# A change to a kernel

A Trainium2 kernel in raw Bass. Each change is traced through the code before it is run; then its result is given, and at the end why.

## The inputs

The reference program's inputs, by name, type and shape:

~~~text
x: float32 [16, 256, 256]
ctx_1024: float32 [16, 256, 256]
mask_BxSxS2_fk0: float32 [16, 256, 256]
L0_xattn_Wq: float32 [256, 256]
L0_xattn_bq: float32 [256]
L0_xattn_Wk: float32 [256, 256]
L0_xattn_bk: float32 [256]
L0_xattn_Wv: float32 [256, 256]
L0_xattn_bv: float32 [256]
L0_xattn_Wo: float32 [256, 256]
L0_xattn_bo: float32 [256]
L0_xattn_Wg: float32 [256, 256]
L0_xattn_bg: float32 [256]
L0_xattn_W1: float32 [1024, 256]
L0_xattn_b1: float32 [1024]
L0_xattn_W2: float32 [256, 1024]
L0_xattn_b2: float32 [256]
L0_xattn_g1: float32 [256]
L0_xattn_be1: float32 [256]
L0_xattn_g2: float32 [256]
L0_xattn_be2: float32 [256]
L1_xattn_ln1_s: float32 [256]
L1_xattn_ln1_b: float32 [256]
L1_xattn_sa_wq: float32 [256, 256]
L1_xattn_sa_wk: float32 [256, 256]
L1_xattn_sa_wv: float32 [256, 256]
L1_xattn_sa_wo: float32 [256, 256]
L1_xattn_ln2_s: float32 [256]
L1_xattn_ln2_b: float32 [256]
L1_xattn_ca_wq: float32 [256, 256]
L1_xattn_ca_wk: float32 [256, 256]
L1_xattn_ca_wv: float32 [256, 256]
L1_xattn_ca_wo: float32 [256, 256]
L1_xattn_ln3_s: float32 [256]
L1_xattn_ln3_b: float32 [256]
L1_xattn_mlp_w1: float32 [256, 1024]
L1_xattn_mlp_b1: float32 [1024]
L1_xattn_mlp_w2: float32 [1024, 256]
L1_xattn_mlp_b2: float32 [256]
~~~

## The kernel

This version passes the check below. Parts that the changes do not touch are left out, as marked.

~~~python
from contextlib import ExitStack
import concourse.bass as bass
from concourse import mybir
F32 = mybir.dt.float32
F32R = mybir.dt.float32r
BF16 = mybir.dt.bfloat16
ALU = mybir.AluOpType
ACT = mybir.ActivationFunctionType
AX_X = mybir.AxisListType.X
P = 128
B, S, D = 16, 256, 256
H, HD = 16, 16
FF = 1024
KC = D // P
TT = S // P
FT = FF // P
CH = 4
BLK = 32
NPASS = 3
MLP = (0, 2)
KEYED = (1, 2)
ALL = (0, 1, 2)
# ... lines 23 to 25 left out
NBLK = len(Q_PARTS)
ROWS = NBLK * HD
NSPLIT = 3
TOP = CH * NSPLIT
VW = HD + 1
HEAD = tuple(8 * (c // 2) + 2 * j + c % 2 for c in range(CH) for j in range(CH))
# ... lines 32 to 34 left out
WQ, WK, WV, WO, WG = range(5)
C_LN, C_LN2, C_BQ, C_BK, C_B1, NCOL = 0, 12, 20, 22, 24, 40
R_BV, R_BO, R_BG, R_B2, NROW = 0, 1, 2, 3, 5
UNITS = (("a", 0, (WQ, WK, WV)), ("a", 0, (WO, WG)), ("w1", 0, ()), ("w2", 0, ()),
# ... lines 39 to 53 stand in the diff
    def __init__(self, p, c, i=None):
        self.p, self.c, self.i, self.par = p, c, i, c % 2
        self.b = c if i is None else i * 2 + c
        self.first = i is None and c == 0
# ... lines 58 to 64 left out
        self.nxt2, self.nxt, self.cur = at(2), at(1), at(0)
        self.prev, self.old, self.older = at(-1), at(-2), at(-3)
# ... lines 67 to 75 left out
class Event:
    def __init__(self, sem, per=1, passes=ALL, credit=0):
        self.sem, self.per, self.passes, self.credit = sem, per, passes, credit
    def after(self, task, k=None):
        before = B * sum(q < task.p for q in self.passes)
        if task.p not in self.passes:
            return before * self.per + self.credit
        k = self.per if k is None else k
        const = (before + task.c) * self.per + k + self.credit
        return const if task.i is None else task.i * (2 * self.per) + const
class DmaEvent:
    def __init__(self, sems, dmas=1, passes=ALL, credit=0):
        self.sems, self.dmas, self.passes, self.credit = sems, dmas, passes, credit
    def of(self, task):
        return self.sems[task.par]
    def after(self, task):
        before = B * sum(q < task.p for q in self.passes)
        const = 16 * (self.dmas * ((before + task.c) // 2 + 1) + self.credit)
        return const if task.i is None else task.i * (16 * self.dmas) + const
def two_layers(nc, x, ctx, mask, wa, wm1, wm2, cols, rows, ident, out):
    with ExitStack() as es:
        def sb(name, shape, dt=F32):
            return es.enter_context(nc.sbuf_tensor(name, shape, dt))
        def sem(name):
            return es.enter_context(nc.semaphore(name))
        def ev(name, per=1, passes=ALL, credit=0):
            return Event(sem(name), per, passes, credit)
# ... lines 103 to 108 left out
        ident_sb = sb("ident_sb", [P, P])
        cols_sb = sb("cols_sb", [P, NCOL])
        rows_sb = sb("rows_sb", [P, NROW, D])
# ... lines 112 to 116 left out
        tf_a, tf_b = sb("tf_a", [P, KC, S]), sb("tf_b", [P, KC, S])
        xt_hi, xt_lo = sb("xt_hi", [P, KC, S], F32R), sb("xt_lo", [P, KC, S], F32R)
# ... lines 119 to 121 left out
        q_f, k_f = sb("q_f", [P, KC, S]), sb("k_f", [P, KC, S])
        q_part, k_part = sb("q_part", [P, 3, KC, S], BF16), sb("k_part", [P, 3, KC, S], BF16)
        q_stack, k_stack = sb("q_stack", [ROWS + TOP, 2, H, S], BF16), sb("k_stack", [ROWS + TOP, 2, H, S], BF16)
        v_sb = sb("v_sb", [P, 2, TT, H, VW])
        prob = sb("prob", [P, 4, TT, S])
        neg_max = sb("neg_max", [P, 4, TT])
        top = sb("top", [P, 2, TT, CH])
        top_part = sb("top_part", [P, 2, TT, CH, NSPLIT], BF16)
        top_rest = sb("top_rest", [P, TT, CH])
        zeros = sb("zeros", [P, TT, CH])
# ... lines 132 to 135 left out
        o_q = sb("o_q", [P, CH, S // BLK, BLK])
        rden = sb("rden", [P, CH, S // BLK])
        o_n = sb("o_n", [P, KC, S // BLK, BLK])
        o_f = sb("o_f", [P, KC, S])
        ot_hi, ot_lo = sb("ot_hi", [P, KC, S], F32R), sb("ot_lo", [P, KC, S], F32R)
# ... lines 141 to 143 left out
        x2t_hi, x2t_lo = sb("x2t_hi", [P, KC, S], F32R), sb("x2t_lo", [P, KC, S], F32R)
# ... lines 145 to 149 left out
        s_ps = es.enter_context(nc.psum_tensor("s_ps", [P, 2, 512], F32))
        t_ps = es.enter_context(nc.psum_tensor("t_ps", [P, 2, 512], F32))
        o_ps = es.enter_context(nc.psum_tensor("o_ps", [P, 512], F32))
        m_ps = es.enter_context(nc.psum_tensor("m_ps", [P, 512], F32))
        d_ps = es.enter_context(nc.psum_tensor("d_ps", [P, 2, 512], F32))
        x_mid = nc.dram_tensor("x_mid", (2, B, S, D), F32, kind="Internal").ap()
# ... lines 156 to 159 left out
        passed = sem("passed")
# ... lines 161 to 164 left out
        q_written, k_written = dev("q_written", KC), dev("k_written", KC)
        stacked, stored = dev("stacked", 2 * NBLK), dev("stored", credit=1)
        xt_mm, ct_mm, x2t_mm = ev("xt_mm"), ev("ct_mm", 1, (0,)), ev("x2t_mm", 1, MLP)
        q_mm, k_mm, v_mm = ev("q_mm"), ev("k_mm"), ev("v_mm")
        s_mm, t_mm, pv_mm = ev("s_mm", H), ev("t_mm", H, (0,)), ev("pv_mm", CH)
# ... lines 170 to 175 stand in the diff
        top_row, e_done = ev("top_row", CH, KEYED), ev("e_done", H, KEYED)
        h_done = ev("h_done", 4, MLP)
        setup, chosen, zeroed = sem("setup"), sem("chosen"), sem("zeroed")
        causal_made, unit_hi, unit_lo = sem("causal_made"), sem("unit_hi"), sem("unit_lo")
# ... lines 180 to 196 stand in the diff
            return (st.cur, h - back) if h >= back else (st.prev, h - back + H)
        def head_at(st, h, lag, passes):
            t, ht = earlier_head(st, h, lag)
            return (t, ht) if has(t, passes) else (None, 0)
        def chunk_at(st, h, back=0):
            for t, n in ((st.cur, h), (st.prev, h + H)):
                n -= (PV_LAG[t.p] if t else 0) + back
                if t and n % CH == 0 and 0 <= n < H:
                    return t, n // CH
            return None, 0
# ... lines 207 to 233 left out
        def _(sp):
# ... lines 235 to 241 left out
            def slot(st, h):
# ... lines 243 to 323 left out
                if h == 15 and has(st.old, MLP):
                    sp.wait_ge(y_done.sem, y_done.after(st.old))
                    sp.sem_inc(passed, 1)
                    dst = x_mid[0, st.old.b] if st.old.p == 0 else out[st.old.b]
# ... lines 328 to 333 left out
        def _(pe):
            mm = nc.tensor.matmul
# ... lines 336 to 342 left out
            def flip(dst, src):
                for k in range(KC):
                    for t in range(TT):
                        last = nc.tensor.transpose(dst[:, k * S + t * P:k * S + (t + 1) * P],
                                                   src[:, t, k * P:(k + 1) * P], ident_sb[:, :])
                return last
            def features(bank, w, src_hi, src_lo):
                for m in range(KC):
                    c = slice(m * P, (m + 1) * P)
                    last = product(d_ps[:, bank, m * S:(m + 1) * S],
                                   [(w_hi[:, w, k, c], w_lo[:, w, k, c], src_hi[:, k, :], src_lo[:, k, :])
                                    for k in range(KC)])
                return last
            def bank_1_free(st):
                if st.nxt:
                    pe.wait_ge(v_done.sem, v_done.after(st.nxt))
                elif has(st.old, MLP):
                    pe.wait_ge(h_done.sem, h_done.after(st.old))
                else:
                    pe.wait_ge(x2_done.sem, x2_done.after(st.old))
            def by_token(bank, sources, opens=True, closes=True):
                for t in range(TT):
                    c = slice(t * P, (t + 1) * P)
                    last = product(d_ps[:, bank, t * D:(t + 1) * D],
                                   [(a_hi[:, k, c], a_lo[:, k, c], w_hi[:, w, k, :], w_lo[:, w, k, :])
                                    for a_hi, a_lo, w in sources for k in range(KC)],
                                   opens and t == 0, closes and t == TT - 1)
                return last
            def weights(task, units):
                if task.first:
                    pe.wait_ge(unit_hi, units[task.p] + 1)
                    pe.wait_ge(unit_lo, units[task.p] + 1)
            def scores(st, h):
                t = st.cur
                if h == 0:
                    pe.wait_ge(stacked.of(t), stacked.after(t))
                before, hb = earlier_head(st, h, 2)
                if before:
# ... lines 381 to 388 stand in the diff
                before, hb = (t, h - 2) if h >= 2 else (st.prev if t is st.cur else st.old, h + H - 2)
                if before and h % 2:
                    pe.wait_ge(pt_odd.sem, pt_odd.after(before, hb // 2 + 1))
                elif before:
                    pe.wait_ge(pt_even.sem, pt_even.after(before, hb // 2 + 1))
# ... lines 394 to 399 left out
            def top_rows(st, t, c):
                pe.wait_ge(top_3.sem, top_3.after(t, c + 1))
                before = st.prev if t is st.cur else st.old
# ... lines 403 to 411 left out
            def keyed_scores(st, t, h):
# ... lines 413 to 417 left out
                before, hb = (t, h - 2) if h >= 2 else (st.prev if t is st.cur else st.old, h + H - 2)
# ... lines 419 to 424 left out
                for k in range(TT):
                    lo = P if (t.p == 1 and k) else 0
# ... lines 427 to 432 left out
            def values(st, t, c):
                if c == 0:
                    pe.wait_ge(v_done.sem, v_done.after(t))
                    before = st.prev if t is st.cur else st.old
                else:
                    before = t
# ... lines 439 to 449 left out
                if before:
                    pe.wait_ge(o_done.sem, o_done.after(before, (c - 1) % CH + 1))
                for k in range(TT):
# ... lines 453 to 469 stand in the diff
                    pe.wait_ge(x2_hat_done.sem, x2_hat_done.after(st.old))
                    if st.nxt:
                        pe.wait_ge(xt_f.sem, xt_f.after(st.nxt))
                    elif has(st.older, MLP):
                        pe.wait_ge(x2t_f.sem, x2t_f.after(st.older))
# ... lines 475 to 481 stand in the diff
                    elif st.cur:
                        pe.wait_ge(v_done.sem, v_done.after(st.cur))
                    features(1, WQ, xt_hi, xt_lo).then_inc(q_mm.sem, 1)
                kv = (ct_hi, ct_lo) if has(st.nxt, (2,)) else (xt_hi, xt_lo)
                if h == 3 and has(st.nxt):
                    if has(st.nxt, (2,)):
                        pe.wait_ge(ct_landed.of(st.nxt), ct_landed.after(st.nxt))
                    if st.cur:
                        pe.wait_ge(k_done.sem, k_done.after(st.cur))
# ... lines 491 to 496 stand in the diff
                        pe.wait_ge(x2t_f.sem, x2t_f.after(st.old))
                    else:
                        pe.wait_ge(xt_f.sem, xt_f.after(st.nxt))
                    flip(m_ps, c_in).then_inc(ct_mm.sem, 1)
                if 5 <= h <= 8 and has(st.old, MLP):
# ... lines 502 to 515 stand in the diff
                    else:
                        pe.wait_ge(h_done.sem, h_done.after(st.old, n - 1))
                    for f in range(2):
                        c = slice((2 * n + f) * P, (2 * n + f + 1) * P)
                        last = product(d_ps[:, n % 2, f * S:(f + 1) * S],
# ... lines 521 to 527 stand in the diff
                        pe.wait_ge(q_done.sem, q_done.after(st.nxt))
                    by_token(1, [(*kv, WV)]).then_inc(v_mm.sem, 1)
                if h == GATE_AT and has(st.prev, (0,)):
                    weights(st.prev, UNIT_O)
                    pe.wait_ge(ct_h.sem, ct_h.after(st.prev))
                    pe.wait_ge(ct_l.sem, ct_l.after(st.prev))
                    bank_1_free(st)
                    by_token(1, [(ct_hi, ct_lo, WG)], closes=False)
                if has(st.prev) and h == O_AT[st.prev.p]:
                    t = st.prev
                    pe.wait_ge(ot_h.sem, ot_h.after(t))
                    pe.wait_ge(ot_l.sem, ot_l.after(t))
# ... lines 540 to 543 left out
                if h in W2_AT and has(st.old, MLP):
                    part = W2_AT.index(h)
# ... lines 546 to 551 left out
                    for t, f, n in terms[part * each:(part + 1) * each]:
# ... lines 553 to 555 left out
                        last = mm(d_ps[:, 0, t * D:(t + 1) * D], lhs, rhs, start=(f == 0 and n == 0),
                                  stop=(f == FT - 1 and n == 2))
                    if part == len(W2_AT) - 1:
# ... lines 559 to 566 stand in the diff
                        pe.wait_ge(xt_f.sem, xt_f.after(st.nxt))
                    flip(m_ps, x_in[:, st.nxt2.par]).then_inc(xt_mm.sem, 1)
                t, ht = head_at(st, h, T_LAG, KEYED)
                if t:
                    keyed_scores(st, t, ht)
# ... lines 572 to 576 left out
        def _(act):
# ... lines 578 to 585 left out
            def probs(st, h):
                t = st.cur
                act.wait_ge(u_done.sem, u_done.after(t, h + 1))
                for q in range(TT):
                    last = nc.scalar.activation(prob[:, h % 4, q, :], prob[:, h % 4, q, :], ACT.Exp,
                                                bias=neg_max[:, h % 4, q:q + 1], scale=-1.0)
# ... lines 592 to 598 left out
            def top_copies(t, c):
                act.wait_ge(top_mm.sem, top_mm.after(t, c + 1))
                first = HEAD[CH * c]
# ... lines 602 to 652 stand in the diff
                    if st.old:
                        act.wait_ge(x2t_h.sem, x2t_h.after(st.old))
                        act.wait_ge(x2t_l.sem, x2t_l.after(st.old))
                        act.wait_ge(ct_l.sem, ct_l.after(st.old))
                    nc.scalar.activation(tf_b[:, :, :], m_ps[:, :].rearrange("p (k s) -> p k s", k=KC), ACT.Copy)\
                        .then_inc(ct_f.sem, 1)
                if 6 <= h <= 9 and has(st.old, MLP):
# ... lines 660 to 663 left out
                        act.wait_ge(h_l.sem, h_l.after(st.old, n - 1))
                    for f in range(2):
                        c = C_B1 + FT * MLP.index(st.old.p) + 2 * n + f
# ... lines 667 to 678 stand in the diff
                    ring_free(act, st, t, ht)
                    nc.scalar.activation(prob_t[:, ht % 8], t_ps[:, 0, :], ACT.Copy).then_inc(pt_even.sem, 1)
                if has(st.cur, (0,)):
# ... lines 682 to 684 left out
        def _(dve):
            v = nc.vector
            v.memset(o_ps[:, :], 0.0).then_inc(setup, 1)
            dve.wait_ge(const_landed, 48)
            v.tensor_scalar(cols_sb[:, C_BQ:C_BQ + KC], cols_sb[:, C_BQ:C_BQ + KC], -0.25, None, ALU.mult)\
                .then_inc(setup, 1)
            v.memset(v_sb[:, :, :, :, HD:VW], 1.0).then_inc(setup, 1)
# ... lines 692 to 699 stand in the diff
                if t.p == 2:
                    v.tensor_reduce(top[:, h // CH % 2, :, h % CH], s_ps[:, h % 2, :].rearrange("p (q k) -> p q k", q=TT),
                                    AX_X, ALU.min).then_inc(u_done.sem, 1)
                    return
                before, hb = earlier_head(st, h, 4)
# ... lines 705 to 710 left out
                dve.sem_inc(passed, 1)
                for q in range(TT):
                    n = (q + 1) * P if t.p == 1 else S
                    bias = causal[:, q, 0:n] if t.p == 1 else bias_sb[:, t.par, q, 0:n]
                    least = top[:, h // CH % 2, q, h % CH:h % CH + 1] if t.p == 1 else neg_max[:, h % 4, q:q + 1]
# ... lines 716 to 735 stand in the diff
                last.then_inc(done.sem, 1)
            def aggregate(task, st_t, mv_t, ve_t, eps, stats_done, mv_done, ve_done):
                dve.wait_ge(stats_done.sem, stats_done.after(task))
                dve.sem_inc(passed, 1)
# ... lines 740 to 742 left out
                dve.wait_ge(mv_done.sem, mv_done.after(task))
                v.tensor_scalar(ve_t[:, :], mv_t[:, :, 1], eps, None, ALU.add).then_inc(ve_done.sem, 1)
            def normalise(dst, src, mv_t, rstd_t, done):
                for t in range(TT):
# ... lines 747 to 761 stand in the diff
                                               o_q[:, 2 * g:2 * g + 2, :, 0:HD],
                                               rden[:, 2 * g:2 * g + 2].unsqueeze(3)
# ... lines 764 to 804 stand in the diff
                        dve.wait_ge(ct_stored.of(st.old), ct_stored.after(st.old))
                    v.tensor_copy(ct_hi[:, :, :], tf_b[:, :, :]).then_inc(ct_h.sem, 1)
                if 7 <= h <= 10 and has(st.old, MLP):
# ... lines 808 to 818 stand in the diff
                        dve.wait_ge(ln_mv.sem, ln_mv.after(st.nxt))
                    statistics(x_in[:, st.nxt2.par], stats, ln_stats)
                if h == 10 and has(st.nxt2):
                    if st.nxt:
# ... lines 823 to 841 stand in the diff
                if has(st.prev) and h == O_AT[st.prev.p] + 1:
                    t = st.prev
                    dve.wait_ge(proj_mm.sem, proj_mm.after(t))
# ... lines 845 to 867 left out
                if h == 15 and has(st.old, MLP):
# ... lines 869 to 872 left out
                    v.tensor_tensor(y_sb[:, :, :], d_ps[:, 0, :].rearrange("p (t d) -> p t d", t=TT),
                                    x2[:, st.old.par], ALU.add).then_inc(y_done.sem, 1)
                if has(st.cur):
                    score_guard(st, h)
                t, ht = head_at(st, h, LAG, (0,))
                if t and ht % 2:
# ... lines 879 to 885 stand in the diff
                    v.tensor_copy(xt_hi[:, :, :], tf_a[:, :, :]).then_inc(xt_h.sem, 1)
                if st.s is not None:
                    for u in UNIT_AT.get((st.s, h), ()):
# ... lines 889 to 895 left out
        def _(pool):
# ... lines 897 to 901 left out
                            pattern=[[P, TT], [-1, S]], channel_multiplier=1).then_inc(causal_made, 1)
            g.memset(later[:, :], 0.0).then_inc(causal_made, 1)
# ... lines 904 to 909 stand in the diff
            pool.wait_ge(causal_made, 6)
            def sub(dst, a, b, done):
                if b.dtype == F32R:
                    b = b.bitcast(F32)
# ... lines 914 to 931 stand in the diff
                if h == 6 and has(st.nxt):
                    pool.wait_ge(k_p2.sem, k_p2.after(st.nxt))
                    sub(k_part[:, 2], k_f[:, :, :], k_part[:, 1], k_p3.sem)
                if h == 6 and has(st.prev, (0,)):
                    pool.wait_ge(ct_h.sem, ct_h.after(st.prev))
                    sub(ct_lo[:, :, :], tf_b[:, :, :], ct_hi[:, :, :], ct_l.sem)
                if 7 <= h <= 10 and has(st.old, MLP):
                    n = h - 7
                    pool.wait_ge(h_h.sem, h_h.after(st.old, n + 1))
                    sub(h_lo[:, 2 * n:2 * n + 2, :], h_f[:, n % 2], h_hi[:, 2 * n:2 * n + 2, :], h_l.sem)
# ... lines 942 to 950 stand in the diff
                    g.tensor_tensor(x2[:, st.old.par], x2[:, st.old.par], per_token(r), ALU.add)\
                        .then_inc(x2b_done.sem, 1)
                if h == 10 and has(st.nxt2):
                    pool.wait_ge(ln_ve.sem, ln_ve.after(st.nxt2))
# ... lines 955 to 960 left out
                if st.s is not None:
                    for u in UNIT_AT.get((st.s, h), ()):
                        pool.wait_ge(unit_hi, u + 1)
                        _, place, hi, lo = unit_io(u)
# ... lines 965 to 995 left out
~~~

## The check

Each version is built for the chip and then run in the instruction-level simulator with its race detector on. The run must end, and the outputs must be finite and agree with the reference within bounds. A version can fail by a data race, a semaphore race, a deadlock, NaN or inf, wrong values, a read of memory that it has not written, or a refusal by the build. The simulator fills memory that was never written with NaN and refuses most reads of bytes that still belong to an earlier tile. The race detector takes semaphore waits and drains, with what follows from them, as order. Queue order serves between TensorE's matmuls and transposes, except in the row-tile case below; on another engine it does not order a compute instruction's write after an earlier compute instruction's read, whatever the distance. It also counts as data races, when nothing orders them, two engines on one PSUM bank and 32-partition quadrant, reads included; two matmuls from different row tiles of one tiling mode into one bank and quadrant; and two Pool instructions in which different Q7 cores both read or both write the same 16 partitions, the cores being counted from each operand's start partition. A wait on an engine's compute instruction covers its earlier compute instructions. Most reads of SBUF or PSUM bytes last written under another tensor's name are refused, padding included.

## Change 1, to the kernel above

~~~diff
--- before.py
+++ after.py
@@ -39,15 +39,17 @@
          ("a", 1, (WQ, WK, WV)), ("a", 1, (WO,)), ("w1", 1, ()), ("w2", 1, ()),
          ("a", 2, (WQ, WK, WV)), ("a", 2, (WO,)))
 LAG = 3
-T_LAG, E_LAG = 6, 7
-PV_LAG = (8, 11, 11)
-V_AT = 10
+R_LAG, T_LAG, E_LAG = 6, 7, 8
+PV_LAG = (8, 12, 12)
+V_AT = (4, 10, 10)
+NORM_AT = 10
 UNIT_AT = {(-2, 14): (0,), (-1, 13): (1,), (0, 3): (2,), (0, 12): (3,),
            (14, 12): (4,), (16, 13): (5,), (17, 9): (6,), (17, 14): (7,), (30, 12): (8,), (32, 13): (9,)}
 UNIT_LOAD_AT = {(-2, 2): 0, (-1, 0): 1, (-1, 14): 2, (0, 5): 3, (1, 0): 4, (15, 0): 5, (17, 1): 6, (17, 11): 7,
                 (18 - 1, 15): 8, (31, 0): 9}
 UNIT_QKV, UNIT_O = {0: 0, 1: 4, 2: 8}, {0: 1, 1: 5, 2: 9}
-GATE_AT, W2_AT = 12, (11, 12, 14)
+FIRST = (0,)
+GATE_AT, W2_AT = 10, (11, 12, 14)
 O_AT = (13, 14, 13)
 UNIT_W1, UNIT_W2 = {0: 2, 2: 6}, {0: 3, 2: 7}
 class Task:
@@ -170,6 +172,10 @@
         top_mm, st_mm = ev("top_mm", CH, KEYED), ev("st_mm", H, KEYED)
         proj_mm = ev("proj_mm")
         w1_mm, w2_mm = ev("w1_mm", 4, MLP), ev("w2_mm", 1, MLP)
+        ot_mm, o2t_mm = ev("ot_mm", TT, FIRST), ev("o2t_mm", 1, FIRST)
+        o_tok, rden_tok = ev("o_tok", TT, FIRST), ev("rden_tok", TT, FIRST)
+        xt_h, ct_h, x2t_h = (ev(n, 1, FIRST) for n in ("xt_h", "ct_h", "x2t_h"))
+        q_p1, k_p1 = ev("q_p1", 1, FIRST), ev("k_p1", 1, FIRST)
         xt_f, ct_f, x2t_f = ev("xt_f"), ev("ct_f", 1, (0,)), ev("x2t_f", 1, MLP)
         q_done, k_done = ev("q_done"), ev("k_done")
         p_done, pt_even = ev("p_done", H, (0,)), ev("pt_even", H // 2, (0,))
@@ -180,17 +186,20 @@
         ln_stats, ln_mv, ln_ve, x_hat = ev("ln_stats"), ev("ln_mv"), ev("ln_ve"), ev("x_hat")
         ln2_stats, ln2_mv = ev("ln2_stats", 1, MLP), ev("ln2_mv", 1, MLP)
         ln2_ve, x2_hat_done = ev("ln2_ve", 1, MLP), ev("x2_hat_done", 1, MLP)
-        xt_h, ct_h, x2t_h, ot_h = ev("xt_h"), ev("ct_h", 1, (0,)), ev("x2t_h", 1, MLP), ev("ot_h")
-        q_p1, q_p2, k_p1, k_p2 = ev("q_p1"), ev("q_p2"), ev("k_p1"), ev("k_p2")
+        ot_h = ev("ot_h")
+        q_p2, k_p2 = ev("q_p2"), ev("k_p2")
         v_done, u_done, pt_odd = ev("v_done"), ev("u_done", H), ev("pt_odd", H // 2, (0,))
         top_1, top_r, top_2, top_3 = (ev(f"top_{n}", CH, KEYED) for n in ("1", "r", "2", "3"))
-        bias_done, rden_done, o_norm = ev("bias_done", 1, (0,)), ev("rden_done"), ev("o_norm")
+        bias_done, rden_done, o_norm = ev("bias_done", 1, (0,)), ev("rden_done", 1, KEYED), ev("o_norm", 1, KEYED)
         o_done, ot_f = ev("o_done", CH), ev("ot_f")
         x2_done, h_h, y_done = ev("x2_done"), ev("h_h", 4, MLP), ev("y_done", 1, MLP, credit=1)
         ln_rstd, ln2_rstd = ev("ln_rstd"), ev("ln2_rstd", 1, MLP)
         xt_l, ct_l, x2t_l, ot_l = ev("xt_l"), ev("ct_l", 1, (0,)), ev("x2t_l", 1, MLP), ev("ot_l")
         q_r, q_p3, k_r, k_p3 = ev("q_r"), ev("q_p3"), ev("k_r"), ev("k_p3")
         res_done, x2b_done, h_l = ev("res_done", 1, (0,)), ev("x2b_done", 1, MLP), ev("h_l", 4, MLP)
+        o_t, o_sb = o_q.rearrange("p c b w -> p c (b w)"), o_n.rearrange("p k b w -> p k (b w)")
+        def head_of(task, h):
+            return HEAD[h] if task.p else h
         def has(task, passes=ALL):
             return task is not None and task.p in passes
         def earlier_head(st, h, back):
@@ -381,8 +390,8 @@
                     pe.wait_ge(u_done.sem, u_done.after(before, hb + 1))
                 for q in range(TT):
                     n = (q + 1) * P if t.p == 1 else S
-                    last = mm(s_ps[:, h % 2, q * S:q * S + n], q_stack[0:ROWS, t.par, HEAD[h], q * P:(q + 1) * P],
-                              k_stack[0:ROWS, t.par, HEAD[h], 0:n], start=True, stop=True)
+                    last = mm(s_ps[:, h % 2, q * S:q * S + n], q_stack[0:ROWS, t.par, head_of(t, h), q * P:(q + 1) * P],
+                              k_stack[0:ROWS, t.par, head_of(t, h), 0:n], start=True, stop=True)
                 last.then_inc(s_mm.sem, 1)
             def transposed_probs(t, h, st):
                 pe.wait_ge(p_done.sem, p_done.after(t, h + 1))
@@ -453,17 +462,28 @@
                     lo = P if (t.p == 1 and k) else 0
                     for j in range(CH):
                         h = CH * c + j
-                        last = mm(o_ps[32 * j:32 * j + VW, lo:S], v_sb[:, t.par, k, HEAD[h], :],
+                        last = mm(o_ps[32 * j:32 * j + VW, lo:S], v_sb[:, t.par, k, head_of(t, h), :],
                                   prob_t[:, h % 8, k * S:k * S + S - lo], start=(k == 0), stop=(k == TT - 1),
                                   tile_position=(0, 32 * j))
                 last.then_inc(pv_mm.sem, 1)
+            def head_tokens(st, q):
+                t = st.prev
+                if q == 0:
+                    pe.wait_ge(o_done.sem, o_done.after(t))
+                    pe.wait_ge(ct_f.sem, ct_f.after(t))
+                else:
+                    pe.wait_ge(o_tok.sem, o_tok.after(t, 1))
+                for c in range(CH):
+                    last = nc.tensor.transpose(m_ps[:, c * P:(c + 1) * P], o_t[:, c, q * P:(q + 1) * P],
+                                               ident_sb[:, :])
+                last.then_inc(ot_mm.sem, 1)
             def slot(st, h):
                 if has(st.cur):
                     scores(st, h)
                 t, ht = head_at(st, h, LAG, (0,))
                 if t:
                     transposed_probs(t, ht, st)
-                t, ht = head_at(st, h, CH + 1, KEYED)
+                t, ht = head_at(st, h, R_LAG, KEYED)
                 if t and ht % CH == 0:
                     top_rows(st, t, ht // CH)
                 if h == 1 and has(st.old, MLP):
@@ -475,7 +495,8 @@
                     flip(m_ps, x2_hat).then_inc(x2t_mm.sem, 1)
                 if h == 2 and has(st.nxt):
                     weights(st.nxt, UNIT_QKV)
-                    pe.wait_ge(xt_h.sem, xt_h.after(st.nxt))
+                    rounded = xt_h if st.nxt.p == 0 else xt_f
+                    pe.wait_ge(rounded.sem, rounded.after(st.nxt))
                     pe.wait_ge(xt_l.sem, xt_l.after(st.nxt))
                     if st.old:
                         pe.wait_ge(x2_done.sem, x2_done.after(st.old))
@@ -491,6 +512,9 @@
                     if st.older:
                         pe.wait_ge(y_done.sem, y_done.after(st.older))
                     features(0, WK, *kv).then_inc(k_mm.sem, 1)
+                if has(st.nxt, FIRST) and h == V_AT[0]:
+                    pe.wait_ge(q_done.sem, q_done.after(st.nxt))
+                    by_token(1, [(*kv, WV)]).then_inc(v_mm.sem, 1)
                 if h == 4 and has(st.prev, (0,)):
                     pe.wait_ge(ctx_landed.of(st.prev), ctx_landed.after(st.prev))
                     if st.old:
@@ -502,14 +526,17 @@
                     n = h - 5
                     if n == 0:
                         weights(st.old, UNIT_W1)
-                        pe.wait_ge(x2t_h.sem, x2t_h.after(st.old))
+                        rounded = x2t_h if st.old.p == 0 else x2t_f
+                        pe.wait_ge(rounded.sem, rounded.after(st.old))
                         pe.wait_ge(x2t_l.sem, x2t_l.after(st.old))
                         if st.nxt:
                             pe.wait_ge(k_done.sem, k_done.after(st.nxt))
                         else:
                             pe.wait_ge(y_done.sem, y_done.after(st.older))
                     elif n == 1:
-                        if st.nxt:
+                        if has(st.nxt, FIRST):
+                            pe.wait_ge(v_done.sem, v_done.after(st.nxt))
+                        elif st.nxt:
                             pe.wait_ge(q_done.sem, q_done.after(st.nxt))
                         else:
                             pe.wait_ge(x2_done.sem, x2_done.after(st.old))
@@ -521,7 +548,12 @@
                                        [(w1_hi[:, k, c], w1_lo[:, k, c], x2t_hi[:, k, :], x2t_lo[:, k, :])
                                         for k in range(KC)])
                     last.then_inc(w1_mm.sem, 1)
-                if h == V_AT and has(st.nxt):
+                if h in (6, 8) and has(st.prev, FIRST):
+                    head_tokens(st, (h - 6) // 2)
+                if h == 10 and has(st.prev, FIRST):
+                    pe.wait_ge(o_tok.sem, o_tok.after(st.prev))
+                    flip(m_ps, o_sb).then_inc(o2t_mm.sem, 1)
+                if has(st.nxt, KEYED) and h == V_AT[st.nxt.p]:
                     if has(st.old, MLP):
                         pe.wait_ge(h_done.sem, h_done.after(st.old))
                     else:
@@ -559,8 +591,8 @@
                         last.then_inc(w2_mm.sem, 1)
                 if h == 13 and has(st.nxt2):
                     pe.wait_ge(x_hat.sem, x_hat.after(st.nxt2))
-                    if has(st.prev, (0,)):
-                        pe.wait_ge(ct_f.sem, ct_f.after(st.prev))
+                    if has(st.prev, FIRST):
+                        pe.wait_ge(ot_f.sem, ot_f.after(st.prev))
                     elif has(st.old, MLP):
                         pe.wait_ge(x2t_f.sem, x2t_f.after(st.old))
                     elif st.nxt:
@@ -602,51 +634,66 @@
                 rows = q_stack[ROWS:ROWS + TOP, t.par, first:first + 2 * CH - 1:2, :]
                 nc.scalar.activation(rows, o_ps[ROWS:ROWS + TOP, S:2 * S].unsqueeze(1).to_broadcast([TOP, CH, S]),
                                      ACT.Copy).then_inc(top_row.sem, 1)
-            def affine(dst, col_g, col_b, done):
-                for k in range(KC):
-                    last = nc.scalar.activation(dst[:, k, :], m_ps[:, k * S:(k + 1) * S], ACT.Identity,
-                                                bias=cols_sb[:, col_b + k:col_b + k + 1],
-                                                scale=cols_sb[:, col_g + k:col_g + k + 1])
+            def affine(outs, col_g, col_b, done):
+                for out_t in outs:
+                    for k in range(KC):
+                        last = nc.scalar.activation(out_t[:, k, :], m_ps[:, k * S:(k + 1) * S], ACT.Identity,
+                                                    bias=cols_sb[:, col_b + k:col_b + k + 1],
+                                                    scale=cols_sb[:, col_g + k:col_g + k + 1])
                 last.then_inc(done.sem, 1)
             def slot(st, h):
                 t, ht = head_at(st, h, E_LAG, KEYED)
                 if t:
                     keyed_probs(st, t, ht)
-                t, ht = head_at(st, h, CH + 1, KEYED)
+                t, c = chunk_at(st, h, 1)
+                if has(t, FIRST):
+                    act.wait_ge(pv_mm.sem, pv_mm.after(t, c + 1))
+                    if c == 0 and st.prev:
+                        act.wait_ge(ot_mm.sem, ot_mm.after(st.prev))
+                    nc.scalar.activation(o_t[:, c, :], o_ps[:, 0:S], ACT.Copy).then_inc(o_done.sem, 1)
+                t, ht = head_at(st, h, R_LAG, KEYED)
                 if t and ht % CH == 0:
                     top_copies(t, ht // CH)
                 if h == 2 and has(st.old, MLP):
                     act.wait_ge(x2t_mm.sem, x2t_mm.after(st.old))
-                    if has(st.old, (0,)):
+                    if has(st.old, FIRST):
                         act.wait_ge(ct_h.sem, ct_h.after(st.old))
                         act.wait_ge(ct_l.sem, ct_l.after(st.old))
                     else:
                         act.wait_ge(x2t_l.sem, x2t_l.after(st.older if has(st.older, MLP) else Task(0, B - 1)))
                     c = C_LN2 + 4 * MLP.index(st.old.p)
-                    affine(tf_b, c, c + 2, x2t_f)
+                    affine((tf_b,) if st.old.p == 0 else (x2t_hi, tf_b), c, c + 2, x2t_f)
                 if h == 3 and has(st.nxt):
                     act.wait_ge(q_mm.sem, q_mm.after(st.nxt))
                     if st.cur:
                         act.wait_ge(q_p3.sem, q_p3.after(st.cur))
+                        if st.nxt.p:
+                            act.wait_ge(q_written.of(st.cur), q_written.after(st.cur))
+                    act.sem_inc(passed, 1)
                     if st.nxt.p == 0:
                         for m in range(KC):
                             last = nc.scalar.activation(q_f[:, m, :], d_ps[:, 1, m * S:(m + 1) * S], ACT.Identity,
                                                         bias=cols_sb[:, C_BQ + m:C_BQ + m + 1], scale=-0.25)
                     else:
-                        last = nc.scalar.activation(q_f[:, :, :], d_ps[:, 1, :].rearrange("p (m s) -> p m s", m=KC),
-                                                    ACT.Copy, scale=-0.25)
+                        for dst in (q_part[:, 0], q_f[:, :, :]):
+                            last = nc.scalar.activation(dst, d_ps[:, 1, :].rearrange("p (m s) -> p m s", m=KC),
+                                                        ACT.Copy, scale=-0.25)
                     last.then_inc(q_done.sem, 1)
                 if h == 4 and has(st.nxt):
                     act.wait_ge(k_mm.sem, k_mm.after(st.nxt))
                     if st.cur:
                         act.wait_ge(k_p3.sem, k_p3.after(st.cur))
+                        if st.nxt.p:
+                            act.wait_ge(k_written.of(st.cur), k_written.after(st.cur))
+                    act.sem_inc(passed, 1)
                     if st.nxt.p == 0:
                         for m in range(KC):
                             last = nc.scalar.activation(k_f[:, m, :], d_ps[:, 0, m * S:(m + 1) * S], ACT.Identity,
                                                         bias=cols_sb[:, C_BK + m:C_BK + m + 1])
                     else:
-                        last = nc.scalar.activation(k_f[:, :, :], d_ps[:, 0, :].rearrange("p (m s) -> p m s", m=KC),
-                                                    ACT.Copy)
+                        for dst in (k_part[:, 0], k_f[:, :, :]):
+                            last = nc.scalar.activation(dst, d_ps[:, 0, :].rearrange("p (m s) -> p m s", m=KC),
+                                                        ACT.Copy)
                     last.then_inc(k_done.sem, 1)
                 if h == 5 and has(st.prev, (0,)):
                     act.wait_ge(ct_mm.sem, ct_mm.after(st.prev))
@@ -667,12 +714,22 @@
                         last = nc.scalar.activation(h_f[:, n % 2, f, :], d_ps[:, n % 2, f * S:(f + 1) * S], ACT.Relu,
                                                     bias=cols_sb[:, c:c + 1])
                     last.then_inc(h_done.sem, 1)
+                if h == 11 and has(st.prev, FIRST):
+                    act.wait_ge(o2t_mm.sem, o2t_mm.after(st.prev))
+                    if st.nxt:
+                        act.wait_ge(xt_l.sem, xt_l.after(st.nxt))
+                    nc.scalar.activation(tf_a[:, :, :], m_ps[:, :].rearrange("p (k s) -> p k s", k=KC), ACT.Copy)\
+                        .then_inc(ot_f.sem, 1)
                 if h == 14 and has(st.nxt2):
                     act.wait_ge(xt_mm.sem, xt_mm.after(st.nxt2))
-                    if st.nxt:
+                    if has(st.prev, FIRST):
+                        act.wait_ge(ot_l.sem, ot_l.after(st.prev))
+                    elif st.nxt:
                         act.wait_ge(xt_l.sem, xt_l.after(st.nxt))
+                    if st.nxt and st.nxt2.p:
+                        act.wait_ge(v_mm.sem, v_mm.after(st.nxt))
                     c = C_LN + 4 * st.nxt2.p
-                    affine(tf_a, c, c + 2, xt_f)
+                    affine((tf_a,) if st.nxt2.p == 0 else (xt_hi, tf_a), c, c + 2, xt_f)
                 t, ht = head_at(st, h, LAG, (0,))
                 if t and ht % 2 == 0:
                     act.wait_ge(t_mm.sem, t_mm.after(t, ht + 1))
@@ -692,8 +749,6 @@
             v.tensor_copy(ident_bf[:, :], ident_sb[:, :]).then_inc(setup, 1)
             v.tensor_reduce(one_hot[ROWS:ROWS + TOP, :], ident_sb[ROWS:ROWS + TOP, ROWS:ROWS + TOP]
                             .rearrange("p (j n) -> p j n", n=NSPLIT), AX_X, ALU.add).then_inc(setup, 1)
-            v.memset(zeros[:, :, :], 0.0).then_inc(zeroed, 1)
-            dve.wait_ge(zeroed, 1)
             def score_guard(st, h):
                 t = st.cur
                 dve.wait_ge(s_mm.sem, s_mm.after(t, h + 1))
@@ -716,20 +771,6 @@
                     last = v.tensor_tensor_reduce(prob[:, h % 4, q, 0:n], s_ps[:, h % 2, q * S:q * S + n], bias,
                                                   1.0, HUGE, ALU.add, ALU.min, least)
                 last.then_inc(u_done.sem, 1)
-            def top_split(st, t, c):
-                dve.wait_ge(u_done.sem, u_done.after(t, CH * (c + 1)))
-                before, cb = (t, c - 2) if c >= 2 else (st.prev if t is st.cur else st.old, c + 2)
-                if has(before, KEYED):
-                    dve.wait_ge(top_mm.sem, top_mm.after(before, cb + 1))
-                src, part = top[:, c % 2], top_part[:, c % 2]
-                v.tensor_tensor(part[:, :, :, 0], src, zeros[:, :, :], ALU.add).then_inc(top_1.sem, 1)
-                dve.wait_ge(top_1.sem, top_1.after(t, c + 1))
-                v.tensor_tensor(top_rest[:, :, :], src, part[:, :, :, 0], ALU.subtract).then_inc(top_r.sem, 1)
-                dve.wait_ge(top_r.sem, top_r.after(t, c + 1))
-                v.tensor_tensor(part[:, :, :, 1], top_rest[:, :, :], zeros[:, :, :], ALU.add).then_inc(top_2.sem, 1)
-                dve.wait_ge(top_2.sem, top_2.after(t, c + 1))
-                v.tensor_tensor(part[:, :, :, 2], top_rest[:, :, :], part[:, :, :, 1], ALU.subtract)\
-                    .then_inc(top_3.sem, 1)
             def statistics(src, st_t, done):
                 for t in range(TT):
                     last = v.bn_stats(st_t[:, t, :], src[:, t, :])
@@ -747,15 +788,42 @@
                     last = v.tensor_scalar(dst[:, t, :], src[:, t, :], mv_t[:, t, 0:1], rstd_t[:, t:t + 1],
                                            ALU.subtract, ALU.mult)
                 last.then_inc(done.sem, 1)
+            def values_out(st):
+                dve.wait_ge(v_mm.sem, v_mm.after(st.nxt))
+                if st.prev:
+                    dve.wait_ge(pv_mm.sem, pv_mm.after(st.prev))
+                for k in range(TT):
+                    dst = v_sb[:, st.nxt.par, k, :, 0:HD]
+                    src = d_ps[:, 1, k * D:(k + 1) * D].rearrange("p (h d) -> p h d", d=HD)
+                    if st.nxt.p == 0:
+                        bv = rows_sb[:, R_BV, :].rearrange("p (h d) -> p h d", d=HD)
+                        last = v.tensor_tensor(dst, src, bv, ALU.add)
+                    else:
+                        last = v.tensor_copy(dst, src)
+                last.then_inc(v_done.sem, 1)
             def slot(st, h):
-                t, ht = head_at(st, h, CH, KEYED)
-                if t and ht % CH == 0:
-                    top_split(st, t, ht // CH)
-                if h == 9 and has(st.prev):
+                if h in (7, 9) and has(st.prev, FIRST):
+                    q = (h - 7) // 2
+                    dve.wait_ge(ot_mm.sem, ot_mm.after(st.prev, q + 1))
+                    if st.old:
+                        dve.wait_ge(o2t_mm.sem, o2t_mm.after(st.old))
+                    o = m_ps[:, :].rearrange("p (h w) -> p h w", w=32)
+                    den = rden[:, 2 * q:2 * q + 2, :].rearrange("p a h -> p (a h)")
+                    v.reciprocal(den, o[:, :, HD]).then_inc(rden_tok.sem, 1)
+                    dve.wait_ge(rden_tok.sem, rden_tok.after(st.prev, q + 1))
+                    v.tensor_tensor(o_sb[:, q, :].rearrange("p (h d) -> p h d", d=HD), o[:, :, 0:HD],
+                                    den.unsqueeze(2).to_broadcast([P, H, HD]), ALU.mult)\
+                        .then_inc(o_tok.sem, 1)
+                if h == 3 and has(st.old, FIRST):
+                    dve.wait_ge(x2t_f.sem, x2t_f.after(st.old))
+                    v.tensor_copy(x2t_hi[:, :, :], tf_b[:, :, :]).then_inc(x2t_h.sem, 1)
+                if has(st.prev, KEYED) and h == NORM_AT:
                     dve.wait_ge(o_done.sem, o_done.after(st.prev))
                     v.reciprocal(rden[:, :, :], o_q[:, :, :, HD]).then_inc(rden_done.sem, 1)
                     dve.wait_ge(rden_done.sem, rden_done.after(st.prev))
-                    if st.old:
+                    if has(st.old, FIRST):
+                        dve.wait_ge(o2t_mm.sem, o2t_mm.after(st.old))
+                    else:
                         dve.wait_ge(ot_f.sem, ot_f.after(st.old))
                     for g in range(KC):
                         last = v.tensor_tensor(o_n[:, g].rearrange("p b (c d) -> p c b d", d=HD),
@@ -764,41 +832,43 @@
                                                .to_broadcast([P, 2, S // BLK, HD]), ALU.mult)
                     last.then_inc(o_norm.sem, 1)
                 t, c = chunk_at(st, h, 1)
-                if t:
+                if has(t, KEYED):
                     dve.wait_ge(pv_mm.sem, pv_mm.after(t, c + 1))
                     last = st.prev if t is st.cur else st.old
-                    if c == 0 and last:
+                    if c == 0 and has(last, FIRST):
+                        dve.wait_ge(ot_mm.sem, ot_mm.after(last))
+                    elif c == 0:
                         dve.wait_ge(o_norm.sem, o_norm.after(last))
                     v.transpose(o_q[:, c].rearrange("p b w -> p (b w)"), o_ps[:, 0:S]).then_inc(o_done.sem, 1)
-                if h == 10 and has(st.prev):
+                if has(st.prev, KEYED) and h == NORM_AT + 1:
                     dve.wait_ge(o_norm.sem, o_norm.after(st.prev))
                     if st.old:
                         dve.wait_ge(ot_l.sem, ot_l.after(st.old))
                     v.transpose(o_f[:, :, :].rearrange("p k s -> p (k s)"),
                                 o_n[:, :].rearrange("p k b w -> p (k b w)")).then_inc(ot_f.sem, 1)
-                if h == 3 and has(st.old, MLP):
-                    dve.wait_ge(x2t_f.sem, x2t_f.after(st.old))
-                    v.tensor_copy(x2t_hi[:, :, :], tf_b[:, :, :]).then_inc(x2t_h.sem, 1)
                 if h == 3 and has(st.nxt, (0,)):
                     dve.wait_ge(mask_landed.of(st.nxt), mask_landed.after(st.nxt))
                     v.tensor_scalar(bias_sb[:, st.nxt.par], bias_sb[:, st.nxt.par], 1.0, -MASKED,
                                     ALU.subtract, ALU.mult).then_inc(bias_done.sem, 1)
-                if h == 4 and has(st.nxt):
+                if h == 4 and has(st.nxt, FIRST):
                     dve.wait_ge(q_done.sem, q_done.after(st.nxt))
                     if st.cur:
                         dve.wait_ge(q_written.of(st.cur), q_written.after(st.cur))
                     v.tensor_copy(q_part[:, 0], q_f[:, :, :]).then_inc(q_p1.sem, 1)
-                if h == 5 and has(st.nxt):
+                if h == 5 and has(st.nxt, FIRST):
                     dve.wait_ge(k_done.sem, k_done.after(st.nxt))
                     if st.cur:
                         dve.wait_ge(k_written.of(st.cur), k_written.after(st.cur))
                     v.tensor_copy(k_part[:, 0], k_f[:, :, :]).then_inc(k_p1.sem, 1)
+                if h == 5 and has(st.nxt):
                     dve.wait_ge(q_r.sem, q_r.after(st.nxt))
                     v.tensor_copy(q_part[:, 1], q_f[:, :, :]).then_inc(q_p2.sem, 1)
+                if has(st.nxt, FIRST) and h == V_AT[0] + 1:
+                    values_out(st)
                 if h == 6 and has(st.nxt):
                     dve.wait_ge(k_r.sem, k_r.after(st.nxt))
                     v.tensor_copy(k_part[:, 1], k_f[:, :, :]).then_inc(k_p2.sem, 1)
-                if h == 6 and has(st.prev, (0,)):
+                if h == 6 and has(st.prev, FIRST):
                     dve.wait_ge(ct_f.sem, ct_f.after(st.prev))
                     if st.old:
                         dve.wait_ge(proj_mm.sem, proj_mm.after(st.old))
@@ -808,11 +878,12 @@
                     n = h - 7
                     dve.wait_ge(h_done.sem, h_done.after(st.old, n + 1))
                     v.tensor_copy(h_hi[:, 2 * n:2 * n + 2, :], h_f[:, n % 2]).then_inc(h_h.sem, 1)
-                if h == 10 and has(st.prev):
+                if has(st.prev) and h == (12 if st.prev.p == 0 else NORM_AT + 1):
                     dve.wait_ge(ot_f.sem, ot_f.after(st.prev))
                     if st.old:
                         dve.wait_ge(proj_mm.sem, proj_mm.after(st.old))
-                    v.tensor_copy(ot_hi[:, :, :], o_f[:, :, :]).then_inc(ot_h.sem, 1)
+                    turned = tf_a if st.prev.p == 0 else o_f
+                    v.tensor_copy(ot_hi[:, :, :], turned[:, :, :]).then_inc(ot_h.sem, 1)
                 if h == 9 and has(st.nxt2):
                     dve.wait_ge(x_landed.of(st.nxt2), x_landed.after(st.nxt2))
                     if st.nxt:
@@ -823,19 +894,8 @@
                         dve.wait_ge(x_hat.sem, x_hat.after(st.nxt))
                         dve.wait_ge(ln_rstd.sem, ln_rstd.after(st.nxt))
                     aggregate(st.nxt2, stats, mv, ve, LN_EPS[st.nxt2.p], ln_stats, ln_mv, ln_ve)
-                if h == V_AT + 1 and has(st.nxt):
-                    dve.wait_ge(v_mm.sem, v_mm.after(st.nxt))
-                    if st.prev:
-                        dve.wait_ge(pv_mm.sem, pv_mm.after(st.prev))
-                    for k in range(TT):
-                        dst = v_sb[:, st.nxt.par, k, :, 0:HD]
-                        src = d_ps[:, 1, k * D:(k + 1) * D].rearrange("p (h d) -> p h d", d=HD)
-                        if st.nxt.p == 0:
-                            bv = rows_sb[:, R_BV, :].rearrange("p (h d) -> p h d", d=HD)
-                            last = v.tensor_tensor(dst, src, bv, ALU.add)
-                        else:
-                            last = v.tensor_copy(dst, src)
-                    last.then_inc(v_done.sem, 1)
+                if has(st.nxt, KEYED) and h == V_AT[st.nxt.p] + 1:
+                    values_out(st)
                 if h == 12 and has(st.nxt2):
                     dve.wait_ge(ln_rstd.sem, ln_rstd.after(st.nxt2))
                     normalise(x_in[:, st.nxt2.par], x_in[:, st.nxt2.par], mv, rstd, x_hat)
@@ -879,7 +939,7 @@
                     dve.wait_ge(t_mm.sem, t_mm.after(t, ht + 1))
                     ring_free(dve, st, t, ht)
                     v.tensor_copy(prob_t[:, ht % 8], t_ps[:, 1, :]).then_inc(pt_odd.sem, 1)
-                if h == 15 and has(st.nxt2):
+                if h == 15 and has(st.nxt2, FIRST):
                     dve.wait_ge(xt_f.sem, xt_f.after(st.nxt2))
                     if st.nxt:
                         dve.wait_ge(v_mm.sem, v_mm.after(st.nxt))
@@ -904,6 +964,8 @@
             pool.wait_ge(causal_made, 4)
             g.affine_select(out=later[:, :], in_=later[:, :], compare_op=ALU.is_ge, fill=MASKED, base=0,
                             pattern=[[1, P]], channel_multiplier=-1).then_inc(causal_made, 1)
+            g.memset(zeros[:, :, :], 0.0).then_inc(zeroed, 1)
+            pool.wait_ge(zeroed, 1)
             pool.wait_ge(const_landed, 48)
             g.tensor_tensor(rows_sb[:, R_BO, :], rows_sb[:, R_BO, :], rows_sb[:, R_BG, :], ALU.add)\
                 .then_inc(causal_made, 1)
@@ -914,18 +976,39 @@
                 g.tensor_tensor(dst, a, b, ALU.subtract).then_inc(done, 1)
             def per_token(row):
                 return rows_sb[:, row, :].unsqueeze(1).to_broadcast([P, TT, D])
+            def top_split(st, t, c):
+                pool.wait_ge(u_done.sem, u_done.after(t, CH * (c + 1)))
+                before, cb = (t, c - 2) if c >= 2 else (st.prev if t is st.cur else st.old, c + 2)
+                if has(before, KEYED):
+                    pool.wait_ge(top_mm.sem, top_mm.after(before, cb + 1))
+                src, part = top[:, c % 2], top_part[:, c % 2]
+                g.tensor_tensor(part[:, :, :, 0], src, zeros[:, :, :], ALU.add).then_inc(top_1.sem, 1)
+                pool.wait_ge(top_1.sem, top_1.after(t, c + 1))
+                g.tensor_tensor(top_rest[:, :, :], src, part[:, :, :, 0], ALU.subtract).then_inc(top_r.sem, 1)
+                pool.wait_ge(top_r.sem, top_r.after(t, c + 1))
+                g.tensor_tensor(part[:, :, :, 1], top_rest[:, :, :], zeros[:, :, :], ALU.add).then_inc(top_2.sem, 1)
+                pool.wait_ge(top_2.sem, top_2.after(t, c + 1))
+                g.tensor_tensor(part[:, :, :, 2], top_rest[:, :, :], part[:, :, :, 1], ALU.subtract)\
+                    .then_inc(top_3.sem, 1)
             def slot(st, h):
+                t, ht = head_at(st, h, CH, KEYED)
+                if t and ht % CH == 0:
+                    top_split(st, t, ht // CH)
                 if h == 15 and has(st.nxt2):
-                    pool.wait_ge(xt_h.sem, xt_h.after(st.nxt2))
+                    rounded = xt_h if st.nxt2.p == 0 else xt_f
+                    pool.wait_ge(rounded.sem, rounded.after(st.nxt2))
                     sub(xt_lo[:, :, :], tf_a[:, :, :], xt_hi[:, :, :], xt_l.sem)
                 if h == 3 and has(st.old, MLP):
-                    pool.wait_ge(x2t_h.sem, x2t_h.after(st.old))
+                    rounded = x2t_h if st.old.p == 0 else x2t_f
+                    pool.wait_ge(rounded.sem, rounded.after(st.old))
                     sub(x2t_lo[:, :, :], tf_b[:, :, :], x2t_hi[:, :, :], x2t_l.sem)
                 if h == 4 and has(st.nxt):
-                    pool.wait_ge(q_p1.sem, q_p1.after(st.nxt))
+                    rounded = q_p1 if st.nxt.p == 0 else q_done
+                    pool.wait_ge(rounded.sem, rounded.after(st.nxt))
                     sub(q_f[:, :, :], q_f[:, :, :], q_part[:, 0], q_r.sem)
                 if h == 5 and has(st.nxt):
-                    pool.wait_ge(k_p1.sem, k_p1.after(st.nxt))
+                    rounded = k_p1 if st.nxt.p == 0 else k_done
+                    pool.wait_ge(rounded.sem, rounded.after(st.nxt))
                     sub(k_f[:, :, :], k_f[:, :, :], k_part[:, 0], k_r.sem)
                     pool.wait_ge(q_p2.sem, q_p2.after(st.nxt))
                     sub(q_part[:, 2], q_f[:, :, :], q_part[:, 1], q_p3.sem)
@@ -942,9 +1025,10 @@
                 if h == 10 and has(st.prev, (0,)):
                     pool.wait_ge(res_landed.of(st.prev), res_landed.after(st.prev))
                     g.tensor_tensor(x_res[:, :, :], x_res[:, :, :], per_token(R_BO), ALU.add).then_inc(res_done.sem, 1)
-                if h == 10 and has(st.prev):
+                if has(st.prev) and h == (12 if st.prev.p == 0 else NORM_AT + 1):
                     pool.wait_ge(ot_h.sem, ot_h.after(st.prev))
-                    sub(ot_lo[:, :, :], o_f[:, :, :], ot_hi[:, :, :], ot_l.sem)
+                    turned = tf_a if st.prev.p == 0 else o_f
+                    sub(ot_lo[:, :, :], turned[:, :, :], ot_hi[:, :, :], ot_l.sem)
                 if h == 12 and has(st.old, MLP):
                     pool.wait_ge(x2_hat_done.sem, x2_hat_done.after(st.old))
                     r = R_B2 + MLP.index(st.old.p)
~~~

### Trace

1. Hunks in order.
   - Constants: R_LAG 6, T_LAG 7, E_LAG 8, PV_LAG (8,12,12), V_AT (4,10,10), GATE_AT 12→10.
   - Semaphores: ot_mm, o2t_mm, o_tok, rden_tok added. xt_h, ct_h, x2t_h, q_p1, k_p1 become pass-0 only; rden_done and o_norm KEYED only. o_t and o_sb are views of o_q and o_n.
   - PE: head_of picks the head in q_stack, k_stack, v_sb; head_tokens and a flip go through m_ps; pass-0 V moves to slot 4 (d_ps bank 1); w1 n=1 has a new wait; slot 13 waits ot_f.
   - ACT: o_ps→o_t copy in pass 0; affine into xt_hi/x2t_hi; q_part[:,0], k_part[:,0]; ot_f into tf_a.
   - DVE: zeros and top_split leave; values_out, token normalisation and new slots arrive.
   - Pool: zeros, top_split, changed waits for the subtractions.

2. Head order. In pass 0, chunk c, column j now holds head 4c+j at PSUM partitions 32j. The transpose of `o_t[:, c, q*P:(q+1)*P]` puts it at m_ps columns 128c+32j = 32(4c+j), so "p (h w)" with w=32 gives 16 heads in natural order, with the denominator at w=16. o_sb[:, q, 16h+d] is the natural feature. The old path gave row 128g+32j+16c'+d, which is head 8g+2j+c' = HEAD[4c+j], also natural. The weights therefore still match. Rows 17..31 of each o_ps quadrant come from `v.memset(o_ps[:, :], 0.0)`, so the transpose reads finite data.

3. m_ps. The q=0 transposes wait `ct_f` (ACT's last read) and o_done=4; q=1 waits o_tok 1; the flip waits o_tok 2; slot 13 waits ot_f of st.prev. Each overwrite follows the previous reader. Closed.

4. o_done and ot_f now have two incrementing engines. Could DVE's first o_done of task (1,0) meet a wait meant for ACT's last of (0,15)? DVE waits pv_mm of (1,0), and PE's values c=0 first waited `o_done.after(before, (c - 1) % CH + 1)` = all four of (0,15). For ot_f, DVE waits ot_l of st.old, which follows ot_h and ACT's ot_f. Both are ordered.

5. top_split on Pool. Does DVE overwrite top[:, c%2] while Pool reads chunk c-2? DVE waits s_mm of head 4c, issued in PE slot 4c. PE passed top_rows for c-2 in slot 4(c-2)+6 = 4c-2, after its top_3 wait. Pool's read is therefore finished.
   top_rest has one buffer. Pool's u_done wait of 4c+4 rests on s_mm in slot 4c+3, after top_rows(c-1) in slot 4c+2 waited top_3(c-1). Closed. zeros is written and awaited on Pool first.

6. tf_a. ACT slot 11 waits xt_l of st.nxt, whose Pool instruction followed DVE's xt_h; DVE and Pool read tf_a in slot 12; ACT slot 14 waits ot_l of st.prev. Closed. xt_hi for KEYED tasks is written by ACT after v_mm of st.nxt, which covers PE's earlier Q and K products. Closed.

7. q_part[:,0] from ACT. ACT waits q_p3 and q_written of st.cur; DVE's part 1 is behind q_r, Pool's sub behind q_done. The SP lines that read the parts are left out; nothing is concluded about them.

8. rden and o_n in pass 0. The next rden write waits ot_mm, whose PE instruction follows the slot-10 wait on o_tok of the previous task. o_sb waits o2t_mm of st.old. Closed.

9. d_ps bank 1 in a middle step of pass 0, say cur=(0,5), nxt=(0,6), prev=(0,4), old=(0,3).
   - Slot 2: PE writes Q; ACT reads it in slot 3 (q_done).
   - Slot 4: PE waits q_done and writes V; DVE reads it in slot 5 (v_done).
   - Slot 6: w1 n=1 waits `v_done.after(st.nxt)`. Good.
   - Slot 8: w1 n=3 writes bank `n % 2` = 1, after h_done 2 of old.
   - Slot 9: ACT's Relu n=3 reads `d_ps[:, n % 2, f * S:(f + 1) * S]`, bank 1, and brings h_done of old to 4.
   - Slot 10: the gate runs `bank_1_free(st)` and then `by_token(1, [(ct_hi, ct_lo, WG)], closes=False)`, again bank 1.

10. Does bank_1_free cover the Relu? It reads `if st.nxt: pe.wait_ge(v_done.sem, v_done.after(st.nxt))`, and only otherwise h_done. Here st.nxt exists, so the wait is v_done of (0,6), already met in slot 5, before w1 n=1 was even issued. Before the change V came in slot 10 behind `h_done.after(st.old)`, so v_done implied h_done 4. That V block is now under `has(st.nxt, KEYED)`, so with nxt in pass 0 its h_done wait is gone from slot 10.

11. Could another PE wait before the slot-10 gate imply ACT's slot-9 Relu?
    - transposed_probs in slot 10 handles head 7 and waits p_done 8. probs takes its head from its own slot argument, and head 7 belongs to ACT slot 7.
    - pt_odd for head 5 and, in slot 9, pt_even for head 4 come from slots 8 and 7.
    - scores wait u_done of head 8, DVE slot 8. The h_hi copy there is n=1, which has waited only h_done 2.
    - The flip waits o_tok 2, the first work of DVE slot 9, ahead of that slot's h_hi n=2; even that copy waits only h_done 3.
    - ct_h and ct_l belong to slot 6.
    - o_done for chunk 0 is ACT slot 9, but PE waits it only in values c=1, slot 12.
    - weights waits only for a pass's first task.
    No printed wait reaches h_done 4.

12. So a TensorE write and a ScalarE read touch the same bytes of d_ps bank 1 in all quadrants with nothing between them. The Trainium skill's PSUM page says two engines on one bank and quadrant must be kept apart by a semaphore; the hardware does not stall. The wait structure lacks the edge whatever the timing. It repeats in each pass-0 step whose old, prev and nxt are all in pass 0, the first being cur=(0,2).

13. Remaining boundary: with prev=(0,14) and nxt=(1,0), V is in slot 10 ahead of the gate and waits h_done, and the gate then waits that v_done. That step is safe, so the fault lies only in the pass-0 middle.

14. Weighing: the head order, the shared semaphores, tf_a and the moved top_split close. The gate on bank 1 against the fourth w1 Relu does not, and it is met in the third step of pass 0, before any output check. The forecast is a data race on d_ps bank 1, between PE's gate product and ACT's h_done read.

Verdict before the run: it fails with a data race (chance of passing: 6 in 100).

### Result

The version failed with a data race.

~~~text
PsumBankConflict: PSUM bank conflict (core 0): Activation READ(d_ps) and the earlier PE WRITE(d_ps) both use PSUM bank 7, partitions 0-31, and nothing orders them: the earlier instruction is PE instruction #591 and engine Activation is only synchronized with PE instructions through #570.
Prior Instruction I-2024 :  PE Matmult out=[dt.float32@d_ps_set+512:[[1024, 128], [1, 256]]] in=[dt.float32r@w_lo_set+2304:[[2560, 128], [1, 256]], dt.float32r@ct_hl_set+256:[[1024, 128], [1, 128]]] start_tensor_calc=False stop_tensor_calc=False tile_size=(128, 128) tile_position=(0, 0) 
Current Instruction I-8046 : ACT Activation wait:S[h_l]>=R[Activation_tmp_8007] out=[dt.float32@h_f_set+512:[[1024, 128], [1, 256]]] in=[dt.float32@d_ps_set+512:[[1024, 128], [1, 256]], dt.float32@cols_sb_set+30:[[40, 128], [1, 1]], 1, 0] func=ActivationFunctionType.Relu 
~~~

## Trying a fix

Steps 9 to 12 found it: the Matmult on `w_lo`/`ct_hl` into `d_ps_set+512` (bank 7) is the gate product, and the Relu I-8046 reads that bank. PE must wait for `h_done` of `st.old`; `bank_1_free` is the shared guard.

~~~diff
--- before.py
+++ after.py
@@ -366,7 +366,7 @@
                 if st.nxt:
                     pe.wait_ge(v_done.sem, v_done.after(st.nxt))
-                elif has(st.old, MLP):
+                if has(st.old, MLP):
                     pe.wait_ge(h_done.sem, h_done.after(st.old))
-                else:
+                elif not st.nxt:
                     pe.wait_ge(x2_done.sem, x2_done.after(st.old))
             def by_token(bank, sources, opens=True, closes=True):
~~~

The gate now follows all four Relus of `st.old`, so the bank's last reader has finished. No deadlock should arise: the fourth Relu is in ACT slot 9 and needs PE products of slot 8 and earlier work of DVE and Pool. Where `st.nxt` is keyed, the new wait repeats an order that `v_done` already carries. The risk is a second fault behind the first, in the left-out ring, DMA or `o_ps` waits that the new lags and engines rely on. Chance of passing: 77 in 100.

The patched version passed the check.

The pass confirms that PE lacked an order after `h_done` and, within the check, that the added wait brings no deadlock; the patched version was not run on a chip. It cures the fault, since PE now waits for the bank's last reader. It gives up the unsafe overlap of gate and fourth Relu, and keeps the gate at slot 10. The wait could also stand in the gate block itself. The left-out waits named as a risk stay unread.

## Why change 1 failed

The Trainium skill's PSUM page decides it: two engines on one bank and quadrant need a semaphore between them. In the passing kernel V was issued at slot 10 behind `h_done.after(st.old)`, and the gate at slot 12 waited that V's `v_done`, so the order came by way of V. A chip is exposed too (not run): the gate can overwrite w1's result before the Relu reads it, or collide with it.

The trace in hindsight. Steps 9 to 12 decided it, and the result bears them out. On recounting one detail is false: step 1 lists `ct_h` among the semaphores that become pass-0 only, but it was `ev("ct_h", 1, (0,))` before the change already; nothing later rests on it. Step 7 left the SP readers of the parts open. Step 11 leaned on the left-out call of `probs`, and on the left-out call of `values` for slot 12; the missing order is confirmed by the result. The patched version's pass supports, within the check, the closings of steps 2 to 8, since the patch leaves those lines unchanged. Step 13's gate at slot 10 with a keyed `st.nxt` was part of that run as well; the patch adds only a wait there that V had already made.

To carry over. When a producer that shares a PSUM bank is moved earlier, recheck each later wait that used its completion as proof that other users of the bank had finished; here `v_done` ceased to imply the fourth `h_done`.
